# A change to a kernel

A Trainium2 kernel in raw Bass. Each change is traced through the code before it is run; then its result is given, and at the end why.

## The reference

~~~python
import numpy as np
import jax
import jax.numpy as jnp
def _softmax(x, axis=-1):
    return jax.nn.softmax(x, axis=axis)
def _gelu(x):
    return jax.nn.gelu(x, approximate=True)
def _silu(x):
    return jax.nn.silu(x)
def _sigmoid(x):
    return jax.nn.sigmoid(x)
def _layernorm(x, axis=-1, eps=1e-05):
    m = jnp.mean(x, axis=axis, keepdims=True)
    v = jnp.var(x, axis=axis, keepdims=True)
    return (x - m) / jnp.sqrt(v + eps)
def _scatter_add(tgt, idx, src, axis=0):
    return tgt.at[idx].add(src)
def _segment_sum(src, seg, n):
    return jax.ops.segment_sum(src, seg, n)
kernel_name = 'mk_recurrent_d1_jaxref_r8_5989d0'
def setup_inputs(seed: int=0):
    np.random.seed(seed)
    _w = jnp.asarray
    def _L0_attn_setup():
        import jax, jax.numpy as jnp
        import numpy as np
        import math
        B, S, DM = (1, 256, 512)
        H, HKV, HD = (32, 8, 128)
        EPS = 1e-06
        NEG_INF = -1e+30
        def _alibi_slopes(n_heads: int) -> np.ndarray:
            start = 2 ** (-2 ** (-(math.log2(n_heads) - 3)))
            return np.array([start * start ** i for i in range(n_heads)], dtype=np.float32)
        def _rmsnorm(t, w):
            tf = t.astype(jnp.float32)
            inv = jax.lax.rsqrt(jnp.mean(tf * tf, axis=-1, keepdims=True) + EPS)
            return (tf * inv * w).astype(t.dtype)
        key = jax.random.key(seed)
        ks = jax.random.split(key, 5)
        std = 0.02
        return {'x': jax.random.normal(ks[0], (B, S, DM), dtype=jnp.float32), 'Wq': jax.random.normal(ks[1], (H * HD, DM), dtype=jnp.float32) * std, 'Wk': jax.random.normal(ks[2], (HKV * HD, DM), dtype=jnp.float32) * std, 'Wv': jax.random.normal(ks[3], (HKV * HD, DM), dtype=jnp.float32) * std, 'Wo': jax.random.normal(ks[4], (H * HD, DM), dtype=jnp.float32).T * (std / math.sqrt(2 * 32)), 'q_norm_w': jnp.ones((HD,), dtype=jnp.float32), 'k_norm_w': jnp.ones((HD,), dtype=jnp.float32)}
    _L0_attn_in = _L0_attn_setup()
    def _L0_ffn_setup():
        import jax, jax.numpy as jnp
        import numpy as np
        ALPHA = 32
        R = 16
        SCALING = ALPHA / R
        key = jax.random.key(seed)
        k1, k2, k3, k4 = jax.random.split(key, 4)
        B_, S, D = (4, 256, 512)
        H, r, O = (8, R, 512)
        x = jax.random.normal(k1, (B_, S, D), dtype=jnp.float32)
        A = jax.random.normal(k2, (H, r, D), dtype=jnp.float32) * 0.02
        Bm = jax.random.normal(k3, (H, O, r), dtype=jnp.float32) * 0.02
        Wr = jax.random.normal(k4, (H, D), dtype=jnp.float32) * 0.02
        br = jnp.zeros((H,), dtype=jnp.float32)
        return {'x': x, 'A': A, 'B': Bm, 'Wr': Wr, 'br': br}
    _L0_ffn_in = _L0_ffn_setup()
    _d = {'L0_attn_x': _L0_attn_in['x'], 'L0_attn_Wq': _L0_attn_in['Wq'], 'L0_attn_Wk': _L0_attn_in['Wk'], 'L0_attn_Wv': _L0_attn_in['Wv'], 'L0_attn_Wo': _L0_attn_in['Wo'], 'L0_attn_q_norm_w': _L0_attn_in['q_norm_w'], 'L0_attn_k_norm_w': _L0_attn_in['k_norm_w'], 'L0_ffn_A': _L0_ffn_in['A'], 'L0_ffn_B': _L0_ffn_in['B'], 'L0_ffn_Wr': _L0_ffn_in['Wr'], 'L0_ffn_br': _L0_ffn_in['br']}
    _x0 = _d['L0_attn_x']
    _d['L0_attn_x'] = jax.random.normal(jax.random.fold_in(jax.random.key(seed), 1), (2, 512, 512), dtype=_x0.dtype)
    del _x0
    return _d
def reference(L0_attn_x, L0_attn_Wq, L0_attn_Wk, L0_attn_Wv, L0_attn_Wo, L0_attn_q_norm_w, L0_attn_k_norm_w, L0_ffn_A, L0_ffn_B, L0_ffn_Wr, L0_ffn_br):
    def _L0_attn_ref(x, Wq, Wk, Wv, Wo, q_norm_w, k_norm_w):
        import jax, jax.numpy as jnp
        import numpy as np
        import math
        B, S, DM = (1, 256, 512)
        H, HKV, HD = (32, 8, 128)
        EPS = 1e-06
        NEG_INF = -1e+30
        def _alibi_slopes(n_heads: int) -> np.ndarray:
            start = 2 ** (-2 ** (-(math.log2(n_heads) - 3)))
            return np.array([start * start ** i for i in range(n_heads)], dtype=np.float32)
        def _rmsnorm(t, w):
            tf = t.astype(jnp.float32)
            inv = jax.lax.rsqrt(jnp.mean(tf * tf, axis=-1, keepdims=True) + EPS)
            return (tf * inv * w).astype(t.dtype)
        b, s, _ = x.shape
        G = H // HKV
        q = (x @ Wq.T).reshape(b, s, H, HD).transpose(0, 2, 1, 3)
        k = (x @ Wk.T).reshape(b, s, HKV, HD).transpose(0, 2, 1, 3)
        v = (x @ Wv.T).reshape(b, s, HKV, HD).transpose(0, 2, 1, 3)
        q = _rmsnorm(q, q_norm_w)
        k = _rmsnorm(k, k_norm_w)
        qg = q.reshape(b, HKV, G, s, HD)
        scores = jnp.einsum('bkgqd,bksd->bkgqs', qg, k) / math.sqrt(HD)
        slopes = jnp.asarray(_alibi_slopes(H)).reshape(HKV, G)
        pos = jnp.arange(s, dtype=jnp.float32)
        rel = pos[None, :] - pos[:, None]
        bias = jnp.where(rel > 0, NEG_INF, slopes[:, :, None, None] * rel)
        attn = jax.nn.softmax(scores + bias[None], axis=-1)
        out = jnp.einsum('bkgqs,bksd->bkgqd', attn, v)
        out = out.reshape(b, H, s, HD).transpose(0, 2, 1, 3).reshape(b, s, H * HD)
        return out @ Wo.T
    def _L0_ffn_ref(x, A, B, Wr, br):
        import jax, jax.numpy as jnp
        import numpy as np
        ALPHA = 32
        R = 16
        SCALING = ALPHA / R
        H = A.shape[0]
        router_logits = jnp.einsum('bsd,hd->bsh', x, Wr) + br
        scores = H * jax.nn.softmax(router_logits, axis=-1)
        low = jnp.einsum('bsd,hrd->bshr', x, A)
        out = jnp.einsum('bshr,hor,bsh->bso', low, B, scores)
        return SCALING * out
    x = L0_attn_x
    xn = _layernorm(x, axis=-1)
    s = _L0_attn_ref(xn, L0_attn_Wq, L0_attn_Wk, L0_attn_Wv, L0_attn_Wo, L0_attn_q_norm_w, L0_attn_k_norm_w)
    g = _silu(_L0_ffn_ref(xn, L0_ffn_A, L0_ffn_B, L0_ffn_Wr, L0_ffn_br))
    x = x + s * g
    return x
_drawn_inputs = setup_inputs
def setup_inputs(seed=0):
    import zlib
    import numpy as np
    out = dict(_drawn_inputs(seed))
    spreads = {'L0_attn_q_norm_w': (1.0, 0.6), 'L0_attn_k_norm_w': (1.0, 0.6), 'L0_ffn_br': (0.0, 0.8)}
    factors = {'L0_attn_Wq': 8.0,
     'L0_attn_Wk': 8.0,
     'L0_attn_Wv': 8.0,
     'L0_attn_Wo': 8.0,
     'L0_ffn_A': 8.0,
     'L0_ffn_B': 8.0,
     'L0_ffn_Wr': 8.0}
    for name, (base, spread) in spreads.items():
        noise = np.random.default_rng([zlib.crc32(name.encode()), seed]).standard_normal(out[name].shape)
        drawn = base * np.exp(spread * noise) if base else spread * noise
        out[name] = jnp.asarray(drawn.astype(out[name].dtype))
    for name, factor in factors.items():
        out[name] = (out[name] * factor).astype(out[name].dtype)
    return out
~~~

## The kernel

This version passes the check below. Parts that the changes do not touch are left out, as marked.

~~~python
from contextlib import ExitStack
import numpy as np
import concourse.bass as bass
from concourse import mybir
F32 = mybir.dt.float32
F32R = mybir.dt.float32r
ALU = mybir.AluOpType
ACT = mybir.ActivationFunctionType
AX = mybir.AxisListType
P = 128
BATCH, SEQ, DM = 2, 512, 512
HEADS, GROUPS, HD = 32, 8, 128
HPG = HEADS // GROUPS
QB = SEQ // P
BLOCKS = BATCH * QB
UNITS = GROUPS * BLOCKS
KC = DM // P
QW = HPG * HD
NORMED = HPG + 1
QK = NORMED * HD
QKV = QK + HD
EXPERTS, RANK = 8, 16
LOW = EXPERTS * RANK
AW = 256
FFN_SCALE = 2.0 * EXPERTS
LN_EPS, RMS_EPS = 1e-5, 1e-6
MASKED = 1e30
HUGE = 3e38
WARMING = 21
BY_PE = BLOCKS - 2
SILU_SLOT = 4
BY_TURN = QB
EARLY_W = 2
QUAD = 32
QUADS = P // QUAD
C_IDENT = 0
C_DIST = C_IDENT + P
C_SLOPE = C_DIST + SEQ
C_FACTOR = C_SLOPE + HEADS
C_END = C_FACTOR + GROUPS * NORMED
# ... lines 41 to 53 left out
def counter(per_unit):
    n = len(per_unit)
    def value(g, t, e):
        return g * sum(per_unit) + (t // n) * sum(per_unit) + sum(per_unit[:t % n]) + e
    return value
ONE = counter([1] * BLOCKS)
TWO = counter([2] * BLOCKS)
PER_HEAD = counter([HPG] * BLOCKS)
PER_KEY_BLOCK = counter([i + 1 for i in range(QB)] * BATCH)
PER_BATCH = counter(([1] + [0] * (QB - 1)) * BATCH)
WRITTEN = counter([16 * QUADS] * BLOCKS)
MOVED = counter([32] * BLOCKS)
QK_WRITTEN = counter([16 * QUADS] * BLOCKS)
QK_MOVED = counter([16] * BLOCKS)
K_AND_Q_LO = counter(([1] + [2] * (QB - 1)) * BATCH)
def keys_of(t):
    return t % QB + 1
def build(nc, x, wqkv, wo, aw, bt, br, qkw, consts, y):
    with ExitStack() as ctx:
        def sb(name, shape, dt=F32):
            return ctx.enter_context(nc.sbuf_tensor(name, [P, *shape], dt))
        def psum(name, shape):
            return ctx.enter_context(nc.psum_tensor(name, [P, *shape], F32))
        def sem(name):
            return ctx.enter_context(nc.semaphore(name))
# ... lines 79 to 85 left out
        w_raw = sb("w_raw", [KC, QKV])
        w_hi, w_lo = (sb(f"w_{p}", [KC, QKV], F32R) for p in ("hi", "lo"))
        wo_raw = sb("wo_raw", [HPG, DM])
# ... lines 89 to 97 left out
        turning = nc.dram_tensor("turning", (2, QUADS, P, SEQ), F32, kind="Internal").ap()
        qk_squared = squares[:, :].rearrange("p (k n) -> p k n", k=QUADS)
        turning_qk = nc.dram_tensor("turning_qk", (2, QUADS, P, NORMED * QUAD), F32, kind="Internal").ap()
# ... lines 101 to 110 left out
        gate = sb("gate", [BLOCKS, DM])
# ... lines 112 to 132 left out
        aw_raw = squared[:, :, :, :].rearrange("p k s n -> p k (s n)")[:, :, 0:LOW + EXPERTS]
        aw_hi = wo_hi[:, 2:HPG, :].rearrange("p a (b n) -> p (a b) n", b=2)
        aw_lo = wo_lo[:, 2:HPG, :].rearrange("p a (b n) -> p (a b) n", b=2)
        lt_hi = pt_hi[:, 2, :].rearrange("p (a s n) -> p a s n", a=2, s=2)
        lt_lo = pt_lo[:, 2, :].rearrange("p (a s n) -> p a s n", a=2, s=2)
        bt_raw = gate[:, BLOCKS - 1, :]
        late_probs = squared[:, :, :, :].rearrange("p k s n -> p k (s n)")
        x_late = [w_raw[:, :, :].rearrange("p c n -> p (c n)")[:, m * DM:(m + 1) * DM] for m in range(BLOCKS - 2)]
        x_late += [wo_raw[:, m, :] for m in range(2)]
        qkv_ps = psum("qkv_ps", [2, 512])
        score_ps = psum("score_ps", [3, 512])
        turn_ps = psum("turn_ps", [512])
        mix_ps = psum("mix_ps", [512])
        mixed_by_head = mix_ps[:, :].rearrange("p (h n) -> p h n", h=HPG)
        mixed_by_quad = mix_ps[:, :].rearrange("p (a h n) -> p h a n", a=QUADS, h=HPG)
        out_ps = psum("out_ps", [512])
        k_ps = qkv_ps[:, 1, 0:HD]
        v_ps = qkv_ps[:, 1, HD:2 * HD]
        x_turn_ps = [turn_ps[:, :], score_ps[:, 2, :]]
        halves = [slice(0, DM // 2), slice(DM // 2, DM)]
        ffn_ps = [mix_ps, out_ps]
        gate_ps = [ffn_ps[b] for b in (0, 1, 0, 1, 0, 1, 1, 0)]
# ... lines 155 to 181 left out
        logits_done = sem("logits_done")
        route_done = sem("route_done")
        route_inv_done = sem("route_inv_done")
        low_scaled = sem("low_scaled")
        low_turned = sem("low_turned")
        lt_hi_done = sem("lt_hi_done")
        lt_lo_done = sem("lt_lo_done")
        gate_in_done = sem("gate_in_done")
        gate_in_kept = sem("gate_in_kept")
        gate_done = sem("gate_done")
        w_left = sem("w_left")
        w_hi_done = sem("w_hi_done")
        w_lo_done = sem("w_lo_done")
        w_lo_by_dve = sem("w_lo_by_dve")
        w_lo_by_pool = sem("w_lo_by_pool")
        wo_hi_done = sem("wo_hi_done")
        wo_lo_done = sem("wo_lo_done")
        slope_set = sem("slope_set")
        factor_set = sem("factor_set")
        q_ready = sem("q_ready")
        kv_ready = sem("kv_ready")
# ... lines 203 to 242 left out
        def pipeline(eng, slot):
            with eng.Fori(0, GROUPS - 1) as g:
                for t in range(3, BLOCKS + 3):
                    slot(g, t, GROUPS)
            for t in range(3, BY_PE):
                slot(GROUPS - 1, t, 1)
        def here(t, left):
            return 0 <= t < BLOCKS * left
        def by_pe(t, left):
            return left == 1 and t >= BY_PE
        def turn_bank(n):
            return (qkv_ps[:, 0, :], qkv_ps[:, 1, :], turn_ps[:, :], score_ps[:, 2, :])[n]
        def q_ps(u):
            return turn_ps[:, :] if two_banks(u) and u % 2 == 0 else qkv_ps[:, 0, :]
        def two_banks(u):
            return u >= BY_TURN + 2
        def turned_ps(u):
            return (turn_ps[:, :].rearrange("p (h a n) -> p h a n", h=HPG, a=QUADS),
                    (score_ps[:, 2, 0:P] if u < 3 else out_ps[:, 0:P]).rearrange("p (a n) -> p a n", a=QUADS))
        def turned_qk(u):
            return turned_ps(u) if u < BY_TURN else (qk_moved_by_head[:, 0:HPG, :, :], qk_moved_by_head[:, HPG, :, :])
        def score_bank(t, h):
            n = keys_of(t) * P
            if h == 3 and has_half(t):
                return score_ps[:, 2, SEQ // 2:SEQ // 2 + n]
            return score_ps[:, h % (3 if t >= 2 else 2), 0:n]
        def has_half(t):
            return t >= 2 and keys_of(t) <= 2
        def last_turns(t):
            return sum(keys_of(u) for u in range(BY_PE, t))
        def moved_block(t, j):
            return moved[t % 2][:, :, :, j * P // 2:(j + 1) * P // 2]
        def by_quad(part, j):
            return part[:, j, :].rearrange("p (a s n) -> p a s n", a=QUADS, s=2)
        def mixed(u, left):
            return mixed_by_head if by_pe(u, left) else mixed_by_quad
        def o_part(part, u, left):
            by_head = part[:, :, :]
            return by_head if by_pe(u, left) else by_head.rearrange("p h (a n) -> p h a n", a=QUADS)
        block = ctx.enter_context(nc.Block())
        @block.sync
        def _(sp):
            def load_x(t):
                sp.dma_start(x_sb[:, t, :], x[t * P:(t + 1) * P, :]).then_inc(x_loaded[t], 16)
            def load_w(c):
                sp.dma_start(w_raw[:, c, :], wqkv[0:1, :, c * QKV:(c + 1) * QKV].rearrange("a p n -> p (a n)")).then_inc(w_first[c], 16)
# ... lines 289 to 305 left out
            def move(g, t, u):
                i, to = t % QB, moved[t % 2]
                n = (i + 1) * P // 2
                if u is not None:
                    sp.wait_ge(qk_squared_ready, ONE(g, u - BY_TURN, 1))
                    for q in range(QUADS):
                        sp.dma_start(turning_qk[u % 2, q, :, :].rearrange("(k r) n -> r k n", k=QUADS),
                                     qk_squared[q * QUAD:(q + 1) * QUAD, :, :]).then_inc(qk_written, 16)
                for pair in range(2):
                    sp.wait_ge(probs_squared, TWO(g, t, pair + 1))
                    for q in range(QUADS):
                        sp.dma_start(turning[t % 2, q, :, pair * n:(pair + 1) * n].rearrange("(k r) n -> r k n", k=QUADS),
                                     squared[q * QUAD:(q + 1) * QUAD, :, pair, 0:n]).then_inc(probs_written[pair], 16)
                if u is not None:
                    sp.wait_ge(qk_written, QK_WRITTEN(g, u - BY_TURN, 16 * QUADS))
                    sp.dma_start(qk_moved[:, :, :], turning_qk[u % 2, :, :, :].rearrange("q p n -> p q n")).then_inc(qk_moved_ready, 16)
                for pair in range(2):
                    sp.wait_ge(probs_written[pair], WRITTEN(g, t, 16 * QUADS))
                    sp.dma_start(to[:, :, pair, 0:n],
                                 turning[t % 2, :, :, pair * n:(pair + 1) * n].rearrange("q p n -> p q n")).then_inc(probs_moved, 16)
            def next_w(g, chunks):
                sp.wait_ge(kv_ready, ONE(g, 0, 1))
                for c in chunks:
                    sp.dma_start(w_raw[:, c, :], wqkv[bass.ds(g + 1, 1), :, c * QKV:(c + 1) * QKV].rearrange("a p n -> p (a n)")).then_inc(w_loaded, 16)
            def next_wo(g, half):
                sp.wait_ge(wo_lo_done, g * HPG + HPG)
                sp.dma_start(wo_raw[:, 2 * half:2 * half + 2, :].rearrange("p c n -> p (c n)"),
                             wo[bass.ds(g + 1, 1), :, 2 * half * DM:2 * (half + 1) * DM].rearrange("a p n -> p (a n)")).then_inc(wo_loaded, 16)
            def slot(g, t, left):
                if left > 1 and t in (3, 4):
                    next_w(g, range(2 * (t - 3), 2 * (t - 3) + 2))
                if here(t, left):
                    move(g, t, t + 2 if here(t + 2, left) else None)
                if left > 1 and t in (6, 7):
                    next_wo(g, t - 6)
                if left == 1:
                    load_x_again(range(2 * (t - 3), 2 * (t - 3) + 2))
                if left == 1 and t == BY_PE - 1:
                    load_x_again(range(BLOCKS - 2, BLOCKS))
            def load_x_again(blocks):
                if 0 in blocks:
                    sp.wait_ge(kv_ready, ONE(GROUPS - 1, 0, 1))
                if BLOCKS - 1 in blocks:
                    sp.wait_ge(wo_lo_done, GROUPS * HPG)
                for m in blocks:
                    sp.dma_start(x_late[m], x[m * P:(m + 1) * P, :]).then_inc(x_again, 16)
            sp.wait_ge(xt_turned, BLOCKS)
            for t in range(2):
                move(0, t, None)
# ... lines 355 to 366 left out
        def _(pool):
            nc.gpsimd.memset(minus_half[:, :], -0.5).then_inc(half_set, 1)
            nc.gpsimd.memset(eps_sum[:, :], HD * RMS_EPS).then_inc(eps_set, 1)
            nc.gpsimd.memset(acc[:, :, :], 0.0).then_inc(acc_ready, 1)
            pool.wait_ge(half_set, 1)
            pool.wait_ge(eps_set, 1)
            def inverse_std(t):
                pool.wait_ge(var_done, t + 1)
                nc.gpsimd.tensor_tensor(rstd[:, t:t + 1], var_eps[:, t:t + 1], minus_half[:, 0:1], ALU.pow).then_inc(rstd_done, 1)
            def split_w(group, chunks=range(KC)):
                for c in chunks:
                    pool.wait_ge(w_hi_done, group * KC + (c + 1))
                    nc.gpsimd.tensor_tensor(w_lo[:, c, :], w_raw[:, c, :], w_hi[:, c, :].bitcast(F32),
                                            ALU.subtract).then_inc(w_lo_by_pool, 1)
            def split_first_w(c):
                pool.wait_ge(w_hi_done, c + 1)
                nc.gpsimd.tensor_tensor(w_lo[:, c, :], w_raw[:, c, :], w_hi[:, c, :].bitcast(F32),
                                        ALU.subtract).then_inc(w_lo_done, 1)
            def split_wo(group, heads):
                for h in heads:
                    pool.wait_ge(wo_hi_done, group * HPG + (h + 1))
                    nc.gpsimd.tensor_tensor(wo_lo[:, h, :], wo_raw[:, h, :], wo_hi[:, h, :].bitcast(F32),
                                            ALU.subtract).then_inc(wo_lo_done, 1)
            def inverse_rms(g, u):
                pool.wait_ge(sums_ready, ONE(g, u, 1))
                nc.gpsimd.tensor_tensor(sums_eps[:, :], sums[:, :], eps_sum[:, :], ALU.add).then_inc(eps_added, 1)
                pool.wait_ge(eps_added, ONE(g, u, 1))
                nc.gpsimd.tensor_tensor(inv_rms[:, :], sums_eps[:, :], minus_half[:, 0:NORMED],
                                        ALU.pow).then_inc(inv_rms_ready, 1)
                pool.wait_ge(inv_rms_ready, ONE(g, u, 1))
                pool.wait_ge(factor_set, g + (u // BLOCKS + 1))
                nc.gpsimd.tensor_tensor(inv[:, :], inv_rms[:, :], factor[:, :], ALU.mult).then_inc(inv_ready, 1)
            def turned_lo(g, t):
                for j in range(t % QB + 1):
                    pool.wait_ge(pt_hi_ready, PER_KEY_BLOCK(g, t, j + 1))
                    nc.gpsimd.tensor_tensor(by_quad(pt_lo, j), moved_block(t, j), by_quad(pt_hi, j).bitcast(F32),
                                            ALU.subtract).then_inc(pt_lo_by_pool, 1)
            def finish_y(m):
                pool.wait_ge(acc_ready, 1 + ONE(GROUPS - 1, m, 1))
                nc.gpsimd.tensor_tensor(acc[:, m, :], acc[:, m, :], gate[:, m, :], ALU.mult).then_inc(gated_ready, 1)
                pool.wait_ge(gated_ready, m + 1)
                nc.gpsimd.tensor_tensor(acc[:, m, :], acc[:, m, :], x_late[m], ALU.add).then_inc(y_ready, 1)
            def start_last_y():
                for k, m in enumerate((BLOCKS - 2, BLOCKS - 1)):
                    nc.gpsimd.tensor_tensor(acc[:, m, :], acc[:, m, :], gate[:, m, :], ALU.mult).then_inc(rest_gated, 1)
                    pool.wait_ge(rest_gated, k + 1)
                    nc.gpsimd.tensor_tensor(x_late[m], x_late[m], acc[:, m, :], ALU.add).then_inc(rest_ready, 1)
            def slot(g, t, left):
                if here(t + 2, left):
                    inverse_rms(g, t + 2)
                if t % BLOCKS == 5 and here(t + 3, left):
                    split_w(g + 1, range(EARLY_W, KC))
                if t % BLOCKS == 2 and here(t, left) and t > 2:
                    split_wo(g + t // BLOCKS, range(0, HPG))
                if here(t - 1, left):
                    turned_lo(g, t - 1)
            def end(g):
                turned_lo(g, BY_PE - 1)
                pool.wait_ge(gate_done, 1)
                pool.wait_ge(x_again, 16 * BLOCKS)
                for m in range(3):
                    finish_y(m)
                start_last_y()
                for m in range(3, BLOCKS - 2):
                    finish_y(m)
            inverse_std(0)
            split_first_w(0)
            inverse_std(1)
# ... lines 435 to 450 left out
        def _(act):
            def split_w(group, chunks):
                if 0 in chunks:
                    act.wait_ge(w_loaded, group * 16 * KC)
                for c in chunks:
                    if c < EARLY_W:
                        act.wait_ge(w_left, (group - 1) * EARLY_W + (c + 1))
                    nc.scalar.activation(w_hi[:, c, :], w_raw[:, c, :], ACT.Copy).then_inc(w_hi_done, 1)
            def split_first_w(chunks):
                for c in chunks:
                    act.wait_ge(w_first[c], 16)
                    nc.scalar.activation(w_hi[:, c, :], w_raw[:, c, :], ACT.Copy).then_inc(w_hi_done, 1)
            def split_wo(group, heads):
                act.wait_ge(wo_loaded, group * 32 + 16)
                for h in heads:
                    nc.scalar.activation(wo_hi[:, h, :], wo_raw[:, h, :], ACT.Copy).then_inc(wo_hi_done, 1)
            def turned_x_hi(t):
                act.wait_ge(xt_turned, t + 1)
                nc.scalar.activation(xt_hi[:, :, t * P:(t + 1) * P],
                                     x_turn_ps[t % 2].rearrange("p (c n) -> p c n", c=KC),
                                     ACT.Copy).then_inc(xt_hi_done, 1)
            def route_exp(p):
                act.wait_ge(logits_done, 2 * p + 2)
                for b in range(2):
                    nc.scalar.activation(route[:, b, :], logits[:, b, :], ACT.Exp, bias=logit_max[:, b:b + 1], scale=-1.0,
                                         accum_out=route_sum[:, b:b + 1]).then_inc(route_done, 1)
            def turned_low_hi(p):
                act.wait_ge(low_turned, p + 1)
                nc.scalar.activation(lt_hi[:, p % 2, :, :], lt_ps[p], ACT.Copy).then_inc(lt_hi_done, 1)
            def keep_gate_in(t):
                act.wait_ge(gate_in_done, t + 1)
                nc.scalar.activation(gate[:, t, :], gate_ps[t][:, :], ACT.Copy, scale=FFN_SCALE).then_inc(gate_in_kept, 1)
            def gates():
                nc.scalar.activation(gate[:, :, :], gate[:, :, :], ACT.Silu).then_inc(gate_done, 1)
            def exponentials(g, t, heads):
                n = keys_of(t) * P
                for h in heads:
                    act.wait_ge(biased_ready, PER_HEAD(g, t, h + 1))
                    nc.scalar.activation(probs[:, h, 0:n], probs[:, h, 0:n], ACT.Exp, bias=neg_max[:, h:h + 1],
                                         scale=-1.0, accum_out=total[:, h:h + 1]).then_inc(exp_ready, 1)
            def normalize_probs(g, t, heads, to=probs):
                n = keys_of(t) * P
                act.wait_ge(recip_ready, TWO(g, t, heads[0] // 2 + 1))
                for h in heads:
                    nc.scalar.activation(to[:, h, 0:n], probs[:, h, 0:n], ACT.Copy,
                                         scale=recip[:, h:h + 1]).then_inc(probs_ready, 1)
            def mixed_hi(g, u, left):
                act.wait_ge(mix_ready, ONE(g, u, 1))
                nc.scalar.activation(o_part(o_hi, u, left), mixed(u, left), ACT.Copy).then_inc(o_hi_ready, 1)
            def turned_qk_hi(g, u):
                b, ui = u // QB % BATCH, u % QB
                q_turned, k_turned = turned_qk(u)
                ks = k_hi[:, b, ui * P:(ui + 1) * P].rearrange("p (a n) -> p a n", a=QUADS)
                if u < BY_TURN:
                    act.wait_ge(qk_turned, TWO(g, u, 1))
                else:
                    act.wait_ge(qk_moved_ready, QK_MOVED(g, u - BY_TURN, 16))
                nc.scalar.activation((q_hi[:, :] if ui > 0 else q_full).rearrange("p (h a n) -> p h a n", h=HPG, a=QUADS),
                                     q_turned, ACT.Copy).then_inc(qk_hi_ready, 1)
                if u < BY_TURN:
                    act.wait_ge(qk_turned, TWO(g, u, 2))
                if ui == 0:
                    nc.scalar.activation(k_full[:, :].rearrange("p (a n) -> p a n", a=QUADS), k_turned, ACT.Copy,
                                         scale=both_w[:, :]).then_inc(k_full_ready, 1)
                nc.scalar.activation(ks, k_turned, ACT.Copy, scale=both_w[:, :]).then_inc(qk_hi_ready, 1)
            def square_qk(g, u):
                act.wait_ge(q_ready, ONE(g, u, 1))
                if u > BY_TURN:
                    act.wait_ge(qk_written, QK_WRITTEN(g, u - BY_TURN, 0))
                nc.scalar.activation(squares[:, 0:QW], q_ps(u), ACT.Square).then_inc(squares_ready, 1)
                act.wait_ge(kv_ready, ONE(g, u, 1))
                nc.scalar.activation(squares[:, QW:QK], k_ps, ACT.Square).then_inc(squares_ready, 1)
            def value_hi(g, u):
                nc.scalar.activation(v_hi[:, u // QB % BATCH, u % QB, :], v_ps, ACT.Copy).then_inc(v_hi_ready, 1)
            def moved_hi(g, t):
                act.wait_ge(probs_moved, MOVED(g, t, 32))
                if t > 0:
                    act.wait_ge(mix_ready, ONE(g, t, 0))
                for j in range(t % QB + 1):
                    nc.scalar.activation(by_quad(pt_hi, j), moved_block(t, j), ACT.Copy).then_inc(pt_hi_ready, 1)
            def turned_hi(t, n):
                act.wait_ge(probs_turned, last_turns(t) + n + 1)
                if n == 0:
                    act.wait_ge(mix_ready, ONE(GROUPS - 1, t, 0))
                nc.scalar.activation(pt_hi[:, n, :], turn_bank(n), ACT.Copy).then_inc(pt_hi_ready, 1)
            def slot(g, t, left):
                w_due = t % BLOCKS == 5 and here(t + 3, left)
# ... lines 538 to 551 left out
                if wo_due:
                    act.wait_ge(out_ready, ONE(g, t - 2, 0))
                    split_wo(g + t // BLOCKS, range(0, 2))
                if here(t, left):
                    normalize_probs(g, t, range(2, HPG))
                if wo_due:
                    split_wo(g + t // BLOCKS, range(2, HPG))
                if here(t - 2, left):
                    mixed_hi(g, t - 2, left)
                if here(t - 1, left):
                    moved_hi(g, t - 1)
                if left == 1 and t == SILU_SLOT:
                    gates()
            def end(g):
                before, last = BLOCKS - 2, BLOCKS - 1
                exponentials(g, before, range(0, HPG))
                for pair in range(2):
                    act.wait_ge(probs_written[pair], WRITTEN(g, before, 0))
                normalize_probs(g, before, range(0, 2), late_probs)
                normalize_probs(g, before, range(2, HPG), late_probs)
                mixed_hi(g, before - 2, 1)
                turned_qk_hi(g, last)
                moved_hi(g, before - 1)
                exponentials(g, last, range(0, 3))
                mixed_hi(g, before - 1, 1)
                for n in range(keys_of(before)):
                    turned_hi(before, n)
                exponentials(g, last, range(3, HPG))
                normalize_probs(g, last, range(0, 2))
                normalize_probs(g, last, range(2, HPG))
                mixed_hi(g, before, 1)
                for n in range(keys_of(last)):
                    turned_hi(last, n)
                mixed_hi(g, last, 1)
            split_first_w(range(0, 1))
            turned_x_hi(0)
            split_first_w(range(1, KC))
            turned_x_hi(1)
            act.wait_ge(ffn_loaded, 16)
            act.wait_ge(aw_zeroed, 3)
            nc.scalar.activation(aw_hi[:, :, 0:LOW + EXPERTS], aw_raw[:, :, :], ACT.Copy).then_inc(ffn_hi_done, 1)
            square_qk(0, 0)
            value_hi(0, 0)
            act.wait_ge(bt_loaded, 16)
            nc.scalar.activation(bt_hi, bt_raw, ACT.Copy).then_inc(ffn_hi_done, 1)
            route_exp(0)
            turned_x_hi(2)
# ... lines 599 to 601 left out
            turned_low_hi(0)
            act.wait_ge(both_w_set, 1)
            turned_qk_hi(0, 0)
            turned_x_hi(4)
# ... lines 606 to 643 left out
        def _(dve):
# ... lines 645 to 647 left out
            def moments_of(t):
                dve.wait_ge(x_loaded[t], 16)
                nc.vector.bn_stats(bn[:, t, :], x_sb[:, t, :]).then_inc(bn_done, 1)
                dve.wait_ge(bn_done, t + 1)
                nc.vector.bn_aggr(moments[:, t, :], bn[:, t, :]).then_inc(moments_done, 1)
                dve.wait_ge(moments_done, t + 1)
                nc.vector.tensor_scalar(var_eps[:, t:t + 1], moments[:, t, 1:2], LN_EPS, None, ALU.add).then_inc(var_done, 1)
            def normalize_x(t):
                dve.wait_ge(rstd_done, t + 1)
                nc.vector.tensor_scalar(x_sb[:, t, :], x_sb[:, t, :], moments[:, t, 0:1], rstd[:, t:t + 1],
                                        ALU.subtract, ALU.mult).then_inc(xn_done, 1)
            def split_first_w(c):
                dve.wait_ge(w_hi_done, c + 1)
                dve.wait_ge(w_lo_done, c)
                nc.vector.tensor_tensor(w_lo[:, c, :], w_raw[:, c, :], w_hi[:, c, :].bitcast(F32),
                                        ALU.subtract).then_inc(w_lo_done, 1)
            def turned_x_lo(t):
                dve.wait_ge(xt_hi_done, t + 1)
                nc.vector.tensor_tensor(xt_lo[:, :, t * P:(t + 1) * P],
                                        x_turn_ps[t % 2].rearrange("p (c n) -> p c n", c=KC),
                                        xt_hi[:, :, t * P:(t + 1) * P].bitcast(F32), ALU.subtract).then_inc(xt_lo_done, 1)
            def router_logits(p):
                dve.wait_ge(low_done, p + 1)
                for b in range(2):
                    nc.vector.tensor_tensor_reduce(logits[:, b, :], low_ps[p % 2][:, b, LOW:LOW + EXPERTS], br_sb[:, :],
                                                   -1.0, HUGE, ALU.add, ALU.min, logit_max[:, b:b + 1]).then_inc(logits_done, 1)
            def scale_low(p):
                dve.wait_ge(route_done, 2 * p + 2)
                nc.vector.reciprocal(route_inv[:, :], route_sum[:, :]).then_inc(route_inv_done, 1)
                dve.wait_ge(route_inv_done, p + 1)
                for b in range(2):
                    nc.vector.scalar_tensor_tensor(
                        out=low[:, p % 2, b, :].rearrange("p (e r) -> p e r", e=EXPERTS),
                        in0=low_ps[p % 2][:, b, 0:LOW].rearrange("p (e r) -> p e r", e=EXPERTS), scalar=route_inv[:, b:b + 1],
                        in1=route[:, b, :].unsqueeze(2).broadcast_to([P, EXPERTS, RANK]),
                        op0=ALU.mult, op1=ALU.mult).then_inc(low_scaled, 1)
            def turned_low_lo(p):
                dve.wait_ge(lt_hi_done, p + 1)
                nc.vector.tensor_tensor(lt_lo[:, p % 2, :, :], lt_ps[p], lt_hi[:, p % 2, :, :].bitcast(F32),
                                        ALU.subtract).then_inc(lt_lo_done, 1)
            def set_slope(g, t):
                if t > 0:
                    dve.wait_ge(biased_ready, PER_HEAD(g, t, 0))
                col = (g + t // BLOCKS) * HPG
                nc.vector.tensor_copy(slope[:, :], cst[:, bass.ds(col + C_SLOPE, HPG)]).then_inc(slope_set, 1)
                dve.wait_ge(slope_set, g + (t // BLOCKS + 1))
            def set_factor(g, u):
                if u > 0:
                    dve.wait_ge(inv_ready, ONE(g, u, 0))
                col = (g + u // BLOCKS) * NORMED
                nc.vector.tensor_copy(factor[:, :], cst[:, bass.ds(col + C_FACTOR, NORMED)]).then_inc(factor_set, 1)
            def bias(g, t, h, at_end=False):
                n = keys_of(t) * P
                by_twos = t > 2 and not at_end
                if not (by_twos and h % 2 == 1):
                    dve.wait_ge(scores_ready, PER_HEAD(g, t, h + (2 if by_twos else 1)))
                    if t > 0 and h % 2 == 0 and not at_end:
                        dve.wait_ge(probs_squared, TWO(g, t - 1, h // 2 + 1))
                    dve.sem_inc(scores_taken, 1)
                nc.vector.tensor_tensor_reduce(
                    probs[:, h, 0:n], score_bank(t, h), cst[:, C_DIST + SEQ - n:C_DIST + SEQ],
                    slope[:, h:h + 1], HUGE, ALU.add, ALU.min, neg_max[:, h:h + 1]).then_inc(biased_ready, 1)
            def reciprocals(g, t, h):
                dve.wait_ge(exp_ready, PER_HEAD(g, t, h + 2))
                nc.vector.reciprocal(recip[:, h:h + 2], total[:, h:h + 2]).then_inc(recip_ready, 1)
            def square_probs(g, t, h):
                n = keys_of(t) * P
                dve.wait_ge(probs_ready, PER_HEAD(g, t, h + 2))
                if t > 0:
                    dve.wait_ge(probs_written[h // 2], WRITTEN(g, t, 0))
                if t >= 2 and h == 2:
                    dve.wait_ge(pt_lo_by_pool, PER_KEY_BLOCK(g, t - 1, 0))
                blocks = squared[:, :, h // 2, :].rearrange("p k (j h n) -> p h j k n", j=QB, h=HPG // 2)
                nc.vector.transpose(blocks[:, :, 0:keys_of(t), :, :],
                                    probs[:, h:h + 2, 0:n].rearrange("p h (j k n) -> p h j k n", k=QUADS, n=QUAD)).then_inc(probs_squared, 1)
            def turned_qk_lo(g, u):
                b, ui = u // QB % BATCH, u % QB
                ks = slice(ui * P, (ui + 1) * P)
                q_turned, k_turned = turned_qk(u)
                if ui > 0:
                    dve.wait_ge(qk_hi_ready, TWO(g, u, 1))
                    by_quad_of_head = "p (h a n) -> p h a n"
                    nc.vector.tensor_tensor(q_lo[:, :].rearrange(by_quad_of_head, h=HPG, a=QUADS), q_turned,
                                            q_hi[:, :].bitcast(F32).rearrange(by_quad_of_head, h=HPG, a=QUADS),
                                            ALU.subtract).then_inc(qk_lo_ready, 1)
                dve.wait_ge(qk_hi_ready, TWO(g, u, 2))
                nc.vector.scalar_tensor_tensor(out=k_lo[:, b, ks].rearrange("p (a n) -> p a n", a=QUADS), in0=k_turned,
                                               scalar=both_w[:, :],
                                               in1=k_hi[:, b, ks].bitcast(F32).rearrange("p (a n) -> p a n", a=QUADS),
                                               op0=ALU.mult, op1=ALU.subtract).then_inc(qk_lo_ready, 1)
            def mixed_lo(g, u, left):
                dve.wait_ge(o_hi_ready, ONE(g, u, 1))
                nc.vector.tensor_tensor(o_part(o_lo, u, left), mixed(u, left), o_part(o_hi, u, left).bitcast(F32),
                                        ALU.subtract).then_inc(o_lo_ready, 1)
            def square_sums(g, u):
                dve.wait_ge(squares_ready, TWO(g, u, 2))
                nc.vector.tensor_reduce(sums[:, :], squares[:, :].rearrange("p (h d) -> p h d", h=NORMED), AX.X, ALU.add).then_inc(sums_ready, 1)
            def value_lo(g, u):
                b, ui = u // QB % BATCH, u % QB
                dve.wait_ge(v_hi_ready, ONE(g, u, 1))
                nc.vector.tensor_tensor(v_lo[:, b, ui, :], v_ps, v_hi[:, b, ui, :].bitcast(F32), ALU.subtract).then_inc(v_lo_ready, 1)
            def normalize_k(g, u):
                dve.wait_ge(inv_ready, ONE(g, u, 1))
                if u == BY_TURN:
                    dve.wait_ge(qk_turned, TWO(g, u, 0))
                elif u > BY_TURN:
                    dve.wait_ge(qk_squared_ready, ONE(g, u - BY_TURN, 0))
                nc.vector.tensor_tensor(qk_norm[:, HPG, :], k_ps, inv[:, HPG:NORMED].broadcast_to([P, HD]),
                                        ALU.mult).then_inc(k_norm_ready, 1)
            def normalize_q(g, u):
                nc.vector.tensor_tensor(qk_norm[:, 0:HPG, :], q_ps(u).rearrange("p (h d) -> p h d", h=HPG),
                                        inv[:, 0:HPG].unsqueeze(2).broadcast_to([P, HPG, HD]), ALU.mult).then_inc(q_norm_ready, 1)
            def square_both(g, u):
                dve.wait_ge(q_norm_ready, ONE(g, u, 1))
                nc.vector.transpose(qk_squared.rearrange("p k (h n) -> p h k n", h=NORMED),
                                    qk_norm[:, :, :].rearrange("p h (k n) -> p h k n", k=QUADS)).then_inc(qk_squared_ready, 1)
            def split_w(group, chunks):
                for c in chunks:
                    dve.wait_ge(w_hi_done, group * KC + (c + 1))
                    nc.vector.tensor_tensor(w_lo[:, c, :], w_raw[:, c, :], w_hi[:, c, :].bitcast(F32),
                                            ALU.subtract).then_inc(w_lo_by_dve, 1)
            def turned_lo(t, n):
                dve.wait_ge(pt_hi_ready, PER_KEY_BLOCK(GROUPS - 1, t, n + 1))
                nc.vector.tensor_tensor(pt_lo[:, n, :], turn_bank(n), pt_hi[:, n, :].bitcast(F32),
                                        ALU.subtract).then_inc(pt_lo_by_dve, 1)
            def add_out(g, u):
                m = u % BLOCKS
                dve.wait_ge(out_ready, ONE(g, u, 1))
                nc.vector.tensor_tensor(acc[:, m, :], out_ps[:, :], acc[:, m, :], ALU.add).then_inc(acc_ready, 1)
            def last_y(m, k, share, cols):
                dve.wait_ge(rest_ready, m - (BLOCKS - 2) + 1)
                dve.wait_ge(out_ready, ONE(GROUPS - 1, BLOCKS - 2, k + 1))
                nc.vector.tensor_tensor(acc[:, m, cols], share, gate[:, m, cols], ALU.mult).then_inc(share_gated, 1)
                dve.wait_ge(share_gated, k + 1)
                nc.vector.tensor_tensor(acc[:, m, cols], acc[:, m, cols], x_late[m][:, cols], ALU.add).then_inc(last_y_ready, 1)
            def slot(g, t, left):
                if here(t, left):
# ... lines 785 to 799 left out
                if here(t + 2, left):
                    normalize_k(g, t + 2)
                if (t + 3) % BLOCKS == 0 and here(t + 3, left):
                    set_factor(g, t + 3)
                if here(t, left):
                    reciprocals(g, t, 2)
                if here(t + 2, left):
                    normalize_q(g, t + 2)
                    square_both(g, t + 2)
                if here(t - 3, left):
                    add_out(g, t - 3)
                if here(t + 1, left):
                    turned_qk_lo(g, t + 1)
                if here(t, left):
                    square_probs(g, t, 0)
                    square_probs(g, t, 2)
                if here(t - 2, left):
                    mixed_lo(g, t - 2, left)
            def end(g):
                before, last = BLOCKS - 2, BLOCKS - 1
                for h in range(HPG):
                    bias(g, before, h)
                reciprocals(g, before, 0)
                reciprocals(g, before, 2)
                add_out(g, before - 3)
                mixed_lo(g, before - 2, 1)
                turned_qk_lo(g, last)
                add_out(g, before - 2)
                for h in range(3):
                    bias(g, last, h, at_end=True)
                mixed_lo(g, before - 1, 1)
                bias(g, last, 3, at_end=True)
                reciprocals(g, last, 0)
                for n in range(keys_of(before)):
                    turned_lo(before, n)
                reciprocals(g, last, 2)
                add_out(g, before - 1)
                mixed_lo(g, before, 1)
                for n in range(keys_of(last)):
                    turned_lo(last, n)
                last_y(before, 0, out_ps[:, :], slice(0, DM))
                mixed_lo(g, last, 1)
                for k, cols in enumerate(halves):
                    last_y(last, k + 1, score_ps[:, k, 0:DM // 2], cols)
            moments_of(0)
            normalize_x(0)
# ... lines 846 to 859 left out
            dve.wait_ge(small_loaded, 48)
            nc.vector.tensor_tensor(both_w[:, :], qkw_sb[:, 0:1], qkw_sb[:, 1:2], ALU.mult).then_inc(both_w_set, 1)
            set_factor(0, 0)
            set_slope(0, 0)
# ... lines 864 to 933 left out
            def three(out, a_hi, a_lo, b_hi, b_lo, start, stop):
                pe.matmul(out, a_hi, b_hi, start=start, stop=False)
                pe.matmul(out, a_hi, b_lo, start=False, stop=False)
                return pe.matmul(out, a_lo, b_hi, start=False, stop=stop)
# ... lines 938 to 999 left out
            def low_ranks(p):
                if p == 0:
                    pe.wait_ge(ffn_lo_done, 1)
                if p >= 2:
                    pe.wait_ge(gate_in_kept, p + 1)
                pe.wait_ge(xt_lo_done, 2 * p + 2)
                for b in range(2):
                    rows = slice((2 * p + b) * P, (2 * p + b + 1) * P)
                    for c in range(KC):
                        last = three(low_ps[p % 2][:, b, :], xt_hi[:, c, rows], xt_lo[:, c, rows],
                                     aw_hi[:, c, :], aw_lo[:, c, :], c == 0, c == KC - 1)
                last.then_inc(low_done, 1)
            def turn_low(p):
                pe.wait_ge(low_scaled, 2 * p + 2)
                if p == 1:
                    pe.wait_ge(biased_ready, PER_HEAD(0, 0, 3))
                elif p >= 2:
                    pe.wait_ge(biased_ready, PER_HEAD(0, 1, p + 1))
                for b in range(2):
                    tr = pe.transpose(lt_ps[p][:, b, :], low[:, p % 2, b, :], ident)
                tr.then_inc(low_turned, 1)
# ... lines 1021 to 1054 left out
            def turn_q(g, u):
                pe.wait_ge(q_norm_ready, ONE(g, u, 1))
                if u < 3:
                    pe.wait_ge(xt_lo_done, (4, 6, BLOCKS)[u])
                else:
                    pe.wait_ge(qk_lo_ready, K_AND_Q_LO(g, u, 0))
                for h in range(HPG):
                    tr = pe.transpose(turn_ps[:, h * P:(h + 1) * P], qk_norm[:, h, :], ident)
                tr.then_inc(qk_turned, 1)
            def turn_k(g, u):
                pe.wait_ge(k_norm_ready, ONE(g, u, 1))
                if u == 3:
                    pe.wait_ge(gate_in_kept, BLOCKS)
                out = (score_ps[:, 2, 0:P] if u < 3 else out_ps[:, 0:P])
                pe.transpose(out, qk_norm[:, HPG, :], ident).then_inc(qk_turned, 1)
# ... lines 1070 to 1092 left out
            def out(g, u):
                pe.wait_ge(o_lo_ready, ONE(g, u, 1))
                pe.wait_ge(acc_ready, 1 + ONE(g, u - 1, 1))
                for h in range(HPG):
                    if u % BLOCKS == 0:
                        pe.wait_ge(wo_lo_done, (g + u // BLOCKS) * HPG + (h + 1))
                    last = three(out_ps[:, :], o_hi[:, h, :], o_lo[:, h, :], wo_hi[:, h, :], wo_lo[:, h, :], h == 0, h == HPG - 1)
                last.then_inc(out_ready, 1)
            def last_out(g, u):
                pe.wait_ge(o_lo_ready, ONE(g, u, 1))
                pe.wait_ge(biased_ready, PER_HEAD(g, u, HPG))
                for k, cols in enumerate(halves):
                    for h in range(HPG):
                        last = three(score_ps[:, k, 0:DM // 2], o_hi[:, h, :], o_lo[:, h, :],
                                     wo_hi[:, h, cols], wo_lo[:, h, cols], h == 0, h == HPG - 1)
                    last.then_inc(out_ready, 1)
            def slot(g, t, left):
                if here(t, left):
                    for h in range(HPG):
                        scores(g, t, h)
                if here(t - 3, left):
                    out(g, t - 3)
                if here(t - 2, left):
                    mix(g, t - 2, left)
                if here(t + 3, left):
                    project(g, t + 3)
            def end(g):
                before, last = BLOCKS - 2, BLOCKS - 1
                for h in range(HPG):
                    scores(g, before, h)
                out(g, before - 3)
                mix(g, before - 2, 1)
                out(g, before - 2)
                for h in range(3):
                    scores(g, last, h)
                mix(g, before - 1, 1)
                for n in range(keys_of(before)):
                    turn_probs(before, n)
                scores(g, last, 3)
                out(g, before - 1)
                mix(g, before, 1)
                for n in range(2):
                    turn_probs(last, n)
                out(g, before)
                for n in range(2, keys_of(last)):
                    turn_probs(last, n)
                mix(g, last, 1)
                last_out(g, last)
# ... lines 1141 to 1197 left out
def kernel(L0_attn_x, L0_attn_Wq, L0_attn_Wk, L0_attn_Wv, L0_attn_Wo, L0_attn_q_norm_w, L0_attn_k_norm_w,
# ... lines 1199 to 1201 left out
    def by_group(w, heads):
        return np.asarray(w).reshape(GROUPS, heads * HD, KC, P).transpose(0, 3, 2, 1)
# ... lines 1204 to 1219 left out
    args = [nc.dram_tensor(name, a.shape, mybir.dt.from_np(a.dtype), kind="ExternalInput").ap() for name, a in arrays.items()]
    y = nc.dram_tensor("y", (BLOCKS * P, DM), F32, kind="ExternalOutput").ap()
# ... lines 1222 to 1225 left out
~~~

## The check

Each version is built for the chip and then run in the instruction-level simulator with its race detector on. The run must end, and the outputs must be finite and agree with the reference within bounds. A version can fail by a data race, a semaphore race, a deadlock, NaN or inf, wrong values, a read of memory that it has not written, or a refusal by the build. The simulator fills memory that was never written with NaN and refuses most reads of bytes that still belong to an earlier tile.

## Change 1, to the kernel above

~~~diff
--- before.py
+++ after.py
@@ -28,7 +28,6 @@
 HUGE = 3e38
 WARMING = 21
 BY_PE = BLOCKS - 2
-SILU_SLOT = 4
 BY_TURN = QB
 EARLY_W = 2
 QUAD = 32
@@ -139,6 +138,7 @@
         late_probs = squared[:, :, :, :].rearrange("p k s n -> p k (s n)")
         x_late = [w_raw[:, :, :].rearrange("p c n -> p (c n)")[:, m * DM:(m + 1) * DM] for m in range(BLOCKS - 2)]
         x_late += [wo_raw[:, m, :] for m in range(2)]
+        gate_tanh = wo_raw[:, 2:HPG, :]
         qkv_ps = psum("qkv_ps", [2, 512])
         score_ps = psum("score_ps", [3, 512])
         turn_ps = psum("turn_ps", [512])
@@ -188,6 +188,7 @@
         lt_lo_done = sem("lt_lo_done")
         gate_in_done = sem("gate_in_done")
         gate_in_kept = sem("gate_in_kept")
+        gate_tanh_done = sem("gate_tanh_done")
         gate_done = sem("gate_done")
         w_left = sem("w_left")
         w_hi_done = sem("w_hi_done")
@@ -422,7 +423,7 @@
                     turned_lo(g, t - 1)
             def end(g):
                 turned_lo(g, BY_PE - 1)
-                pool.wait_ge(gate_done, 1)
+                pool.wait_ge(gate_done, BLOCKS // 2)
                 pool.wait_ge(x_again, 16 * BLOCKS)
                 for m in range(3):
                     finish_y(m)
@@ -479,9 +480,13 @@
                 nc.scalar.activation(lt_hi[:, p % 2, :, :], lt_ps[p], ACT.Copy).then_inc(lt_hi_done, 1)
             def keep_gate_in(t):
                 act.wait_ge(gate_in_done, t + 1)
-                nc.scalar.activation(gate[:, t, :], gate_ps[t][:, :], ACT.Copy, scale=FFN_SCALE).then_inc(gate_in_kept, 1)
-            def gates():
-                nc.scalar.activation(gate[:, :, :], gate[:, :, :], ACT.Silu).then_inc(gate_done, 1)
+                nc.scalar.activation(gate[:, t, :], gate_ps[t][:, :], ACT.Copy, scale=FFN_SCALE / 2).then_inc(gate_in_kept, 1)
+            def gate_tangents(k):
+                if k == 0:
+                    act.wait_ge(wo_lo_done, GROUPS * HPG)
+                else:
+                    act.wait_ge(gate_done, k)
+                nc.scalar.activation(gate_tanh, gate[:, 2 * k:2 * k + 2, :], ACT.Tanh).then_inc(gate_tanh_done, 1)
             def exponentials(g, t, heads):
                 n = keys_of(t) * P
                 for h in heads:
@@ -560,8 +565,8 @@
                     mixed_hi(g, t - 2, left)
                 if here(t - 1, left):
                     moved_hi(g, t - 1)
-                if left == 1 and t == SILU_SLOT:
-                    gates()
+                if left == 1:
+                    gate_tangents(t - 3)
             def end(g):
                 before, last = BLOCKS - 2, BLOCKS - 1
                 exponentials(g, before, range(0, HPG))
@@ -574,6 +579,7 @@
                 moved_hi(g, before - 1)
                 exponentials(g, last, range(0, 3))
                 mixed_hi(g, before - 1, 1)
+                gate_tangents(3)
                 for n in range(keys_of(before)):
                     turned_hi(before, n)
                 exponentials(g, last, range(3, HPG))
@@ -770,6 +776,10 @@
                 dve.wait_ge(pt_hi_ready, PER_KEY_BLOCK(GROUPS - 1, t, n + 1))
                 nc.vector.tensor_tensor(pt_lo[:, n, :], turn_bank(n), pt_hi[:, n, :].bitcast(F32),
                                         ALU.subtract).then_inc(pt_lo_by_dve, 1)
+            def multiply_gate(k):
+                dve.wait_ge(gate_tanh_done, k + 1)
+                nc.vector.scalar_tensor_tensor(out=gate[:, 2 * k:2 * k + 2, :], in0=gate_tanh, scalar=1.0,
+                                               in1=gate[:, 2 * k:2 * k + 2, :], op0=ALU.add, op1=ALU.mult).then_inc(gate_done, 1)
             def add_out(g, u):
                 m = u % BLOCKS
                 dve.wait_ge(out_ready, ONE(g, u, 1))
@@ -806,6 +816,8 @@
                 if here(t + 2, left):
                     normalize_q(g, t + 2)
                     square_both(g, t + 2)
+                if left == 1 and t > 3:
+                    multiply_gate(t - 4)
                 if here(t - 3, left):
                     add_out(g, t - 3)
                 if here(t + 1, left):
@@ -822,6 +834,7 @@
                 reciprocals(g, before, 0)
                 reciprocals(g, before, 2)
                 add_out(g, before - 3)
+                multiply_gate(2)
                 mixed_lo(g, before - 2, 1)
                 turned_qk_lo(g, last)
                 add_out(g, before - 2)
@@ -833,6 +846,7 @@
                 for n in range(keys_of(before)):
                     turned_lo(before, n)
                 reciprocals(g, last, 2)
+                multiply_gate(3)
                 add_out(g, before - 1)
                 mixed_lo(g, before, 1)
                 for n in range(keys_of(last)):
~~~

### Trace

1. The hunks in order.
 - The constant `SILU_SLOT` goes.
 - `gate_tanh = wo_raw[:, 2:HPG, :]` is a new view, [128, 2, 512] F32, with no new space.
 - A semaphore `gate_tanh_done` is added.
 - Pool `end` waits `gate_done` for `BLOCKS // 2` = 4 instead of 1.
 - `keep_gate_in` scales by `FFN_SCALE / 2` = 8, and `gates()` becomes `gate_tangents(k)`, writing `gate_tanh`.
 - The ACT slot calls `gate_tangents(t - 3)` in the last group; ACT `end` calls `gate_tangents(3)`.
 - DVE gains `multiply_gate(k)`, called in the slot for t > 3 and twice in `end`.

2. Arithmetic. With z = 16·(PSUM value), `gate` now holds z/2. The DVE computes (tanh(z/2) + 1)·z/2. Since sigmoid(z) = (1 + tanh(z/2))/2, this equals z·sigmoid(z), the SiLU of the reference. The scale moved from 16 to 8 in the one visible writer of gate inputs. The value is right.

3. Trip counts. `for t in range(3, BY_PE)` with `BY_PE` = 6 gives t = 3, 4, 5 at `left == 1`. ACT runs k = 0, 1, 2 there and 3 in `end`. DVE runs `t - 4` = 0 at t = 4 and 1 at t = 5, then 2 and 3 in `end`. Each k covers gate blocks 2k and 2k+1, so all 8 blocks are covered once. In the `Fori` body `left` is `GROUPS`, so nothing runs there. `gate_done` ends at 4, the Pool's value.

4. Does `gate_tanh` overlap live bytes of `wo_raw`? `x_late` uses `wo_raw[:, m, :]` for m in 0, 1; the new view uses rows 2 and 3. They are disjoint. `next_wo` writes rows 2 and 3 only for `left > 1`; its last trip is g = 6, t = 7, loading group 7.

5. Are group 7's readers finished before the first tanh write? ACT splits group 7 at g = 6, t = 10, and Pool's `split_wo` there raises `wo_lo_done` once per head after `wait_ge(wo_hi_done, ...)`. `next_wo` waits `g * HPG + HPG`, meaning 4 counts for group 0 and 4 per group after. The value 32 = `GROUPS * HPG` is therefore reached only when head 3 of group 7 has been subtracted. `gate_tangents(0)` waits exactly that. Pool's reads are ordered by it, and ACT's by `wo_hi_done` in the chain. The load preceded them: `split_wo` waits `wo_loaded` at 7·32 + 16 = 240, which is one initial 16 plus seven pairs of 16. Closed, apart from aliases in left-out lines, which cannot be judged.

6. Is the tanh's read of `gate` ordered after `keep_gate_in`, which is on the same engine? Engine order alone is not a completion signal. PE's `turn_k` at u == 3 waits `gate_in_kept` for `BLOCKS`, then raises `qk_turned`; ACT's `turned_qk_hi` for unit 3 waits `qk_turned`. All eight keeps are complete before any group-7 slot on ACT.

7. The handshake. ACT k writes `gate_tanh` and increments `gate_tanh_done`; DVE waits `k + 1`, reads it with `gate[:, 2k:2k+2, :]`, writes the same gate blocks and increments `gate_done`. ACT k+1 waits `gate_done` at k+1 before overwriting `gate_tanh`. So the single scratch is never overwritten while read, and DVE does not overwrite gate blocks ACT is still reading. Each semaphore has one visible incrementing engine, with every increment separated by the handshake, so no wait can be met by a different increment.

8. Could the handshake deadlock in the slots? ACT slot 3 ends with k = 0, needing Pool's work of g = 6, t = 10. That Pool work sits behind `inverse_rms` for unit 12 and `wo_hi_done`, both fed by ACT's slot for t = 10 or earlier. ACT slot 4 ends with k = 1, needing DVE `multiply_gate(0)` in DVE slot 4. Ahead of it there stand the bias and reciprocals of unit 4 and the normalisation of unit 6. `inverse_rms(g, t + 2)` on Pool and its squares belong to slot 4, and the ACT tanh is the last line of its slot; the printed exponentials and `normalize_probs` precede it. DVE's second half (`square_probs`) comes after the multiply and needs only `normalize_probs`, already issued. At t = 5, k = 2 needs `multiply_gate(1)`, which needs the k = 1 tanh of ACT slot 4. No cycle is visible; the slot heads of ACT and DVE are left out.

9. The `end` sections. DVE runs bias and reciprocals of block 6, `add_out`, then `multiply_gate(2)`, needing tanh 2 from ACT slot 5. ACT's `gate_tangents(3)` stands after `mixed_hi(g, before - 1, 1)` and waits `gate_done` 3, which comes from that multiply. Between them DVE needs nothing of ACT past `gate_tangents(3)`. Later `reciprocals(g, last, 2)` needs `exponentials(g, last, range(3, HPG))`, behind the tanh, which is already released. `multiply_gate(3)` then finds `gate_tanh_done` at 4. DVE's `turned_lo(before, n)` uses `turned_hi`, also after the tanh. No circular wait.

10. Does Pool's later release starve anyone? Before the wait at 4 it issues `turned_lo(BY_PE - 1)`, the last piece PE's mix of block 5 needs. What follows, `finish_y` and `start_last_y`, feeds `rest_ready`, awaited by DVE only in `last_y`, well after `multiply_gate(3)`. Safe.

11. Are the final gate readers ordered? Pool reads all gate blocks after `gate_done` 4. DVE's `last_y` waits `rest_ready`, raised by Pool after that wait, so DVE's own write is complete too.

12. Operand legality. The Tanh is SBUF to SBUF on ACT, [128, 2, 512] on each side. `scalar_tensor_tensor` has two SBUF inputs, both starting at partition 0, so the same quadrant, which avoids the hang the Trainium skill describes on its VectorE page for inputs starting in different quadrants. Its output coincides exactly with `in1`; it is a two-tensor operation, outside the two-port modes whose shifted overlap is a hazard. The immediate 1.0 is legal as an fp32 scalar. Rows 2 and 3 are written by the tanh before being read.

13. Weighing. No fault was found. The riskiest access is the tanh write into `wo_raw` rows 2 and 3, closed by `act.wait_ge(wo_lo_done, GROUPS * HPG)`; its reuse is closed by `act.wait_ge(gate_done, k)`. What remains open is only a hidden alias or a hidden use of the old count. The forecast is that the version passes.

Verdict before the run: it passes the check (chance of passing: 88 in 100).

### Result

The version passed the check.

## Why change 1 passed

A near version produced NaN or inf:

~~~text
NonfiniteError: dt.float32@gate_set:[[4096, 128], [1, 1024]]_acted has 2117 nonfinite elements, 1.615142822265625%
~~~

From that version to this one (the hunks that bear on the fault; 10 others are left out):

~~~diff
--- before.py
+++ after.py
@@ -493,14 +481,11 @@
             def keep_gate_in(t):
                 act.wait_ge(gate_in_done, t + 1)
-                nc.scalar.activation(gate[:, t, :], gate_ps[t][:, :], ACT.Copy, scale=FFN_SCALE).then_inc(gate_in_kept, 1)
-            def gate_exponentials(k):
+                nc.scalar.activation(gate[:, t, :], gate_ps[t][:, :], ACT.Copy, scale=FFN_SCALE / 2).then_inc(gate_in_kept, 1)
+            def gate_tangents(k):
                 if k == 0:
                     act.wait_ge(wo_lo_done, GROUPS * HPG)
-                elif k == 1:
-                    act.wait_ge(kv_ready, ONE(GROUPS - 1, 0, 1))
                 else:
-                    act.wait_ge(gate_done, (1, 3)[k - 2])
-                nc.scalar.activation(gate_exp[k % 2 if k < 3 else 0], gate[:, 2 * k:2 * k + 2, :], ACT.Exp,
-                                     scale=-1.0).then_inc(gate_exp_done, 1)
+                    act.wait_ge(gate_done, k)
+                nc.scalar.activation(gate_tanh, gate[:, 2 * k:2 * k + 2, :], ACT.Tanh).then_inc(gate_tanh_done, 1)
             def exponentials(g, t, heads):
                 n = keys_of(t) * P
@@ -792,10 +777,8 @@
                 nc.vector.tensor_tensor(pt_lo[:, n, :], turn_bank(n), pt_hi[:, n, :].bitcast(F32),
                                         ALU.subtract).then_inc(pt_lo_by_dve, 1)
-            def gate_inverse(k):
-                e = gate_exp[k % 2 if k < 3 else 0]
-                dve.wait_ge(gate_exp_done, k + 1)
-                nc.vector.tensor_scalar(e, e, 1.0, None, ALU.add).then_inc(gate_sum_done, 1)
-                dve.wait_ge(gate_sum_done, k + 1)
-                nc.vector.reciprocal(e, e).then_inc(gate_inv_done, 1)
+            def multiply_gate(k):
+                dve.wait_ge(gate_tanh_done, k + 1)
+                nc.vector.scalar_tensor_tensor(out=gate[:, 2 * k:2 * k + 2, :], in0=gate_tanh, scalar=1.0,
+                                               in1=gate[:, 2 * k:2 * k + 2, :], op0=ALU.add, op1=ALU.mult).then_inc(gate_done, 1)
             def add_out(g, u):
                 m = u % BLOCKS
~~~

The easiest place to break was the new activation's range. The gate inputs are large: `ffn_A`, `ffn_B` and `ffn_Wr` are scaled by 8 and the kept value by `FFN_SCALE / 2` = 8. `nc.scalar.activation(gate_tanh, gate[:, 2 * k:2 * k + 2, :], ACT.Tanh)` stays within -1 and 1, so `op0=ALU.add` with 1.0 gives at most 2 and the product with z/2 stays finite.

The near version instead ran `ACT.Exp` with `scale=-1.0` on the full z. In fp32 exp(-z) overflows once z is below about -88.7. The message names `gate_set` with pattern `[[4096, 128], [1, 1024]]`: 4096 = 8 × 512 is the row of `gate` and 1024 two of its blocks, so it is likely the activation over one gate pair. It reports 2117 nonfinite of 131072 elements, 1.615%. Algebraically the later add and reciprocal would turn inf into 0 (not run); the check refuses inf on the way. The deciding rule, that an activation's result may not be nonfinite, comes from the check and the message.

The scratch is kept safe by `act.wait_ge(wo_lo_done, GROUPS * HPG)` first, and by `act.wait_ge(gate_done, k)` on reuse.

On a chip. No chip run of this version is shown, and a pass in the simulator leaves that open.

The trace in hindsight. The forecast was right. Steps 2, 5 and 7 carry it: the identity, the scratch's release and the handshake. Step 2 never asked whether the intermediate stays finite, the risk the near version shows.

Step 8 is false in "needs only `normalize_probs`": `square_probs` also waits `probs_written[h // 2]` and, for h == 2, `pt_lo_by_pool` at `PER_KEY_BLOCK(g, t - 1, 0)`. For t = 4 that count covers blocks up to 2, whose `turned_lo` Pool issues in slot 3, so no cycle follows.

Step 10's "feeds `rest_ready`" holds for `start_last_y` alone; `finish_y` raises `y_ready`.

Step 8's "printed exponentials" is wrong for the ACT slot: there, of the two, only `normalize_probs(g, t, range(2, HPG))` is printed ahead of the tanh, and any call of `exponentials` stands in left-out lines. Step 5's initial 16 of `wo_loaded`, its ACT split at t = 10 (`wo_due` is not printed) and step 8's slot heads rest on left-out lines. The pass settles the simulator's view of aliases and deadlock.

To carry over. When a sigmoid or SiLU is rebuilt from other activations, check the range of every intermediate at the inputs' real scale: exp(-z) overflows in fp32 where tanh(z/2) stays bounded, and this check refuses inf even if a later reciprocal would remove it.
